# A change to a kernel

A Trainium2 kernel in Tile. Each change is traced through the code before it is run; then its result is given, and at the end why.

## The inputs

From the reference program:

~~~python
kernel_name = 'mk_gnn_resnorm_d1_gnn_r8_82d4e1'
~~~

The reference program's inputs, by name, type and shape:

~~~text
x: float32 [12500, 128]
src: int32 [200000]
dst: int32 [200000]
edge_attr_42: float32 [200000, 42]
edge_weight: float32 [200000]
node_vec: float32 [12500]
L0_gnn_w_rel1: float32 [10, 128, 128]
L0_gnn_root1: float32 [128, 128]
L0_gnn_b1: float32 [128]
L0_gnn_w_rel2: float32 [10, 128, 128]
L0_gnn_root2: float32 [128, 128]
L0_gnn_b2: float32 [128]
~~~

## The kernel

This version passes the check below. Parts that the changes do not touch are left out, as marked.

~~~python
from contextlib import ExitStack
import concourse.bass as bass
import concourse.tile as tile
from concourse import bass_isa, mybir
from concourse.bass import ds
from concourse.masks import make_identity
from concourse._compat import with_exitstack
F32 = mybir.dt.float32
BF16 = mybir.dt.bfloat16
I32 = mybir.dt.int32
AF = mybir.ActivationFunctionType
ALU = mybir.AluOpType
AX = mybir.AxisListType
PSUM = bass.MemoryType.PSUM
# ... lines 15 to 17 left out
P = 128
NREL = 10
EMB = 16
RS = 32
WN = 12
KW = NREL * WN
WZ = 48
WMAX = 120
SPREAD = 128
G = 16
QB = 4
# ... lines 29 to 39 left out
YB = 512
RN = 2 * YB
RW = RN + WMAX
RT = 11
# ... lines 44 to 58 left out
def rgcn_resnorm_kernel(ctx: ExitStack, tc: tile.TileContext, x, src, dst, attr, w_rel1, root1, b1,
# ... lines 60 to 74 left out
    assert lap in starts
# ... lines 76 to 87 left out
    assert STEP * E == P * N and C == P and E % GT == 0 and 0 < HALF < P and NT % CT and parts[-1][1] > 1
    assert all(s % P == 0 for s in starts)
    assert all(done_after(k) * STEP + OFF < starts[k] + RN for k in range(NBLK) if done_after(k) < NT)
    assert all(N <= starts[k] + RN for k in range(NBLK) if done_after(k) == NT)
# ... lines 92 to 96 left out
    ER = RT * P
    assert NR <= P and T0 <= 2 * CT and ER < 2048 and 2048 * LOW <= 1 << 24
    epochs = []
    for k in range(K0, K1 + 1):
        r = max(0, -(-(QB * (finished_in(k) + READY) - T0) // RT))
        assert r < NR and (not epochs or epochs[-1][1] < r)
# ... lines 103 to 109 left out
    for k, a, b in rows_of:
        f = starts[k + 1] / N
        groups.append((a, b, min(ER, int(ER * (1 - f) + 4.25 * (ER * f * (1 - f)) ** 0.5) + 1), ER * (1 - f),
                       SIGMAS ** 2 * ER * f * (1 - f)))
        mean += [ER * (1 - f)] * (b - a)
        var += [ER * f * (1 - f)] * (b - a)
    cap_of = [cap for a, b, cap, *_ in groups for _ in range(a, b)]
    def extents(a, b, base):
        to, at = [], base
        for r in range(a, b):
            m, d = sum(mean[a:r]), (SIGMAS ** 2 * sum(var[a:r])) ** 0.5
            e, g = sum(mean[a:r + 1]), (SIGMAS ** 2 * sum(var[a:r + 1])) ** 0.5
            to.append((max(base, int(base + m - d) - 1), int(base + e + g) + 3))
        return to
# ... lines 124 to 129 left out
    def nodes_at(u, at):
        a, b = rows_at(u, at)
        return STEP * (T0 + RT * a) - OFF, min(N - 1, STEP * (T0 + RT * (b + 1)) + OFF + WN)
    sections, slots, extent = [], 0, [{}, {}]
# ... lines 134 to 146 left out
        slots = -(-slots // P) * P
# ... lines 148 to 150 left out
    def floor_of(t):
        return starts[sum(done_after(k) <= t for k in range(NBLK - 1))]
# ... lines 153 to 156 left out
    def width2(u):
        w = row_width(rows_at(u, extent[u >= UX])[1])
        assert w <= WMAX
# ... lines 160 to 175 left out
    gpool = fast.enter_context(tc.tile_pool(name="gpool", bufs=GB))
    dpool = fast.enter_context(tc.tile_pool(name="dpool", bufs=OB))
    first_layer = ExitStack()
    ps_z = first_layer.enter_context(tc.tile_pool(name="ps_z", bufs=5, space=PSUM))
# ... lines 180 to 190 left out
    def rows_from(to, a, c, left, n):
# ... lines 192 to 194 left out
        nc.sync.dma_start(to[:full, :n], bass.AP(a.tensor, a.offset + c * CE - left, [[P, full], [1, n]]))
        if last:
            m = n
            nc.sync.dma_start(to[full:p, :m], bass.AP(a.tensor, a.offset + E - P - left, [[P, 1], [1, m]]))
# ... lines 199 to 210 left out
        t0 = max(0, c * CT - shift)
# ... lines 212 to 216 left out
    def to_edges(to, at, c):
        pt, t0, p = at
        return early(c, nc.vector.tensor_copy(to[:, t0:t0 + p], pt[:, :p]))
# ... lines 220 to 251 left out
    nc.vector.tensor_scalar(riota, iota[:, :NREL], -1.0, float(NREL), op0=ALU.mult, op1=ALU.add)
    bank = ps_c.tile([P, YB], F32, name="bank")
    at = [0]
    def in_bank(n):
        at[0] += n
        assert at[0] <= YB
# ... lines 258 to 266 left out
    first = float(chunk_rows(NCH - 1) * P) - 0.5
# ... lines 268 to 283 left out
    def places():
# ... lines 285 to 289 left out
        for size in (YB, P):
# ... lines 291 to 294 left out
            if size == YB:
                early(0, nc.vector.tensor_scalar(lows, lows, float(YB // P), None, op0=ALU.mult))
        early(0, nc.vector.tensor_scalar(lows, lows, float(P), None, op0=ALU.mult))
        early(0, nc.vector.tensor_scalar(b_f, off, float(OFF), -float(OFF), op0=ALU.min, op1=ALU.max))
# ... lines 299 to 301 left out
        early(0, nc.vector.tensor_scalar(b_i, b_f, 0.0, float(N - 1), op0=ALU.max, op1=ALU.min))
        early(0, nc.vector.tensor_scalar(b_i, b_i, RN - 1, None, op0=ALU.bitwise_and))
        nc.vector.tensor_tensor(off, off, off, op=ALU.mult)
        nc.vector.tensor_scalar(off, off, float(OFF) ** 2 + 0.5, None, op0=ALU.is_gt)
# ... lines 306 to 311 left out
    some = keep.tile([P, 1], F32, name="some")
    def more(to, r, by):
        nc.vector.tensor_scalar(some, place, r - 0.5, float(by), op0=ALU.is_gt, op1=ALU.mult)
        nc.vector.tensor_tensor(to, to, some, op=ALU.add)
    def row_limits():
        nc.vector.memset(seen_below, float(starts[K0 + 1]))
        for i in range(3):
            nc.vector.memset(rooms[:, i:i + 1], float(groups[0][2 + i]))
# ... lines 320 to 329 left out
    def tile_limits():
        u = keep.tile([P, NC2], F32, name="u")
        for c in range(NC2):
            nc.vector.tensor_scalar(u[:, c:c + 1], place, float(c * P), None, op0=ALU.add)
# ... lines 334 to 336 left out
        for to, first in zip(reach_of, (low_of, high_of)):
            nc.vector.memset(to, 0.0)
            for i, t in enumerate(first):
                nc.vector.scalar_tensor_tensor(to, u, t - 0.5, to, op0=ALU.is_gt, op1=ALU.add)
# ... lines 341 to 344 left out
        for r, to in sections[1:]:
            more(first_of, r, to - was)
            was = to
        nc.vector.tensor_scalar(high, low, -1.0, float(16 * TOPN + 15), op0=ALU.mult, op1=ALU.add)
        a, b = reach_of
        nc.vector.tensor_scalar(a, a, -float(STEP * RT), float(TOPN - (STEP * T0 - OFF)), op0=ALU.mult, op1=ALU.add)
        nc.vector.tensor_scalar(b, b, float(STEP * RT), float(STEP * (T0 + RT) + OFF + WN), op0=ALU.mult, op1=ALU.add)
        nc.vector.tensor_scalar(b, b, float(N - 1), -1.0, op0=ALU.min, op1=ALU.mult)
        nc.vector.tensor_scalar(b, b, float(TOPN), None, op0=ALU.add)
# ... lines 354 to 366 left out
    def argmax(c, ty, v, p, n, pool, ri, top):
        early(c, nc.vector.tensor_reduce(top[:p], v, axis=AX.X, op=ALU.max))
        eq = pool.tile([P, n, NREL], F32, name="eq")
        nc.vector.tensor_tensor(eq[:p], v, top[:p, :, None].to_broadcast([p, n, NREL]), op=ALU.is_equal)
        nc.vector.tensor_tensor(eq[:p], eq[:p], ri[:p, None, :].to_broadcast([p, n, NREL]), op=ALU.mult)
        nc.vector.tensor_reduce(top[:p], eq[:p], axis=AX.X, op=ALU.max)
        nc.vector.tensor_scalar(ty, top[:p], -1.0, float(NREL), op0=ALU.mult, op1=ALU.add)
# ... lines 374 to 415 left out
    def keys_turned(c, got, d_f):
# ... lines 417 to 419 left out
        nc.vector.scalar_tensor_tensor(key[:p], got[1][:p], float(WN), key[:p], op0=ALU.mult, op1=ALU.add)
        return turned(key, c)
    def checked(c, d_f):
# ... lines 423 to 426 left out
        nc.vector.tensor_tensor(far[:p], d_f[:p, L + 1:], d_f[:p, :P], op=ALU.is_equal)
# ... lines 428 to 431 left out
        nc.vector.tensor_scalar(f[:p, 1:2], f[:p, 1:2], float(WN) - 0.5, None, op0=ALU.is_gt)
# ... lines 433 to 435 left out
        t0 = max(0, c * CT - 1)
# ... lines 437 to 439 left out
        t0, p, n = window_of(c)
# ... lines 441 to 447 left out
    def same(c, kh, d):
# ... lines 449 to 454 left out
        nc.vector.tensor_tensor(eq[:p], kpP[:p, None, :R].to_broadcast([p, DB, R]), fore, op=ALU.is_equal)
# ... lines 456 to 467 left out
        t0, p, n = window_of(c)
# ... lines 469 to 501 left out
        at = keys_turned(c, got, d_f)
# ... lines 503 to 515 left out
        held = [pc]
        del pc
        at = weights_turned(c, held)
# ... lines 519 to 548 left out
            nc.tensor.transpose(pt[:, t * P:t * P + h], xb[:h, t, :], ident[:h, :h])
        nc.scalar.activation(fT[:, :n], pt[:, :n], AF.Copy)
        return fT
    def summed(fT, k, l):
        n0, n, subs = block(k)
        po = ps_f.tile([P, YB], F32, name="pf")
        nc.tensor.matmul(po[:, :n], rsb[l], fT[:, :n], start=True, stop=False)
        nc.tensor.matmul(po[:, :n], ident, acc[:, n0:n0 + n], start=False, stop=True)
        return shifted(po, k, l)
    def shifted(po, k, l):
        n = block(k)[1]
        tail = {NBLK - 1: "e", NBLK - 2: "d"}.get(k, "")
        a = fin.tile([P, P if tail else YB], F32, name="a" + tail)
        nc.scalar.activation(a[:, :n], po[:, :n], AF.Identity if l else AF.Relu, bias=bsb[l])
        return a
    def block_rows(a, k, l):
        n0, n, subs = block(k)
        pr = ps_f.tile([P, 4, C], F32, name="pf")
        for t, h in subs:
            nc.tensor.transpose(pr[:h, t, :], a[:, t * P:t * P + h], ident)
        if not l:
            nc.sync.dma_start(hT[:, n0:n0 + n], a[:, :n])
            hb = fin.tile([P, 4, C], F32, name="hb")
            for p, s in spans(k):
                nc.scalar.activation(hb[:p, s], pr[:p, s], AF.Copy)
            rows_dma(hb, hD, k, True)
        return pr
    def spans(k):
        n = block(k)[1]
        return [(p, slice(a, b)) for p, a, b in ((P, 0, n // P), (n % P, n // P, -(-n // P))) if p and b > a]
    def normed(k, xb, pr):
        v = fin.tile([P, 4, C], F32, name="v")
        mv = small.tile([P, 4, 2], F32, name="mv")
        rstd = small.tile([P, 4], F32, name="rstd")
        _, n, subs = block(k)
        for p, s in spans(k):
            nc.vector.tensor_tensor(v[:p, s], pr[:p, s], xb[:p, s], op=ALU.add)
        for t, h in subs:
            st = small.tile([P, nc.vector.BN_STATS_DIM], F32, name="st")
            nc.vector.bn_stats(st[:h], v[:h, t, :])
            nc.vector.bn_aggr(mv[:h, t, :], st[:h])
        for p, s in spans(k):
            nc.scalar.activation(rstd[:p, s], mv[:p, s, 1], AF.Sqrt, bias=eps[:p])
            nc.vector.reciprocal(rstd[:p, s], rstd[:p, s])
        o = fin.tile([P, 4, C], F32, name="o")
        for t, h in subs:
            nc.vector.tensor_scalar(o[:h, t, :], v[:h, t, :], mv[:h, t, 0:1], rstd[:h, t:t + 1],
                                    op0=ALU.subtract, op1=ALU.mult)
        rows_dma(o, out, k, True)
    HELD = "clamped to a node on the chip"
    def cleared(l, k, h):
        n0, n, _ = block(k)
        o = n0 % RN
        H = NREL // 2
        nc.scalar.activation(cc[:, l, h * H:(h + 1) * H, o:o + n], zero[:, None, :n].to_broadcast([P, H, n]), AF.Copy)
    def folded(ls, k, w):
        if block(k)[0] % RN or not k:
            return
        s, e = cc[:, ls, :, :w], cc[:, ls, :, RN:RN + w]
        nc.vector.tensor_tensor(s, s, e, op=ALU.add)
        nc.vector.memset(e, 0.0)
    def projected(k, l, last, po=None, more=True, ring=None):
        n0, n, _ = block(k)
        o = n0 % RN
        if po is None:
            po = ps_f.tile([P, YB], F32, name="pf")
        for r in range(NREL if more else 0):
            nc.tensor.matmul(po[:, :n], wsb[l][:, r, :], cc[:, l if ring is None else ring, r, o:o + n],
                             start=(r == 0), stop=False)
        w, f = last
        nc.tensor.matmul(po[:, :n], w, f[:, :n], start=not more, stop=True)
        return po
    def stored(hb, b, k):
        rows_dma(hb, XH[b][:, C:], k, True)
    def gathered(g, j, table, idx, n):
        nc.gpsimd.indirect_dma_start(out=g[:, j * C:(j + n) * C], out_offset=None, in_=table,
                                     in_offset=bass.IndirectOffsetOnAxis(ap=idx, axis=0))
# ... lines 626 to 632 stand in the diff
        if w == WN:
# ... lines 634 to 642 stand in the diff
        lims = [(lo % RN, hi % RN) if lo // RN == hi // RN else (0, RN - 1) for lo, hi in lims]
        vals = nc.values_load_multi_w_load_instructions(
            row, engines=[DVE], min_val=min(a for a, _ in lims), max_val=max(b for _, b in lims),
            skip_runtime_bounds_check_because="clamped to these nodes on the chip")[1]
        return [nc.s_assert_within(v, a, b, skip_runtime_bounds_check_because="clamped to these nodes on the chip")
                for v, (a, b) in zip(vals, lims)]
    def sum_into(ls, zp, at, off, w, shift=0):
        m = NREL * w
        if ls.stop - ls.start == 2:
            s = cc[:, :, :, ds(off, w)]
            z = zp[:, at:at + 2 * m].rearrange("c (l r n) -> c l r n", r=NREL, n=w)
        else:
            s = cc[:, ls.start, :, shift:][:, :, ds(off, w)]
            z = zp[:, at:at + m].rearrange("c (r n) -> c r n", n=w)
        nc.vector.tensor_tensor(s, s, z, op=ALU.add)
    class Later:
        def __init__(self):
            self.due = []
        def at(self, t, f):
            self.due.append((t, f))
        def run(self, t):
            while True:
                now = [d for d in self.due if d[0] <= t]
                if not now:
                    return
                for d in now:
                    self.due.remove(d)
                    d[1](t)
        def job(self, t, g, unit):
            def step(t):
                wait = next(g, None)
                if wait is not None:
                    self.at(t + wait * unit, step)
            self.at(t, step)
    ALL, ONE, TWO = slice(0, 2), slice(0, 1), slice(1, 2)
    END = 1 << 30
    def table_rows(b, a):
        n = min(2 * YB, N - a)
        h = n // P * P
        nc.scalar.dma_start(XH[b][a:a + n, :C], x[a:a + n, :])
        if h:
            nc.scalar.dma_start(XH[b][a:a + h, C:].rearrange("(t p) c -> p t c", p=P),
                                zero[:, None, :C].to_broadcast([P, h // P, C]))
        if n - h:
            nc.scalar.dma_start(XH[b][a + h:a + n, C:], zero[:n - h, :C])
    def layer_1():
        todo = Later()
        done = 0
        zps, ohs, xbs, fTs = {}, {}, {}, {}
        offs, row = None, None
        big = [k for k in range(NBLK) if block(k)[1] == YB]
        def finish(k, t):
            if k < NBLK - 2:
                todo.run(END)
            if k not in fTs:
                xbs[k] = rows_in(k)
                fTs[k] = features_in(k, 0, xbs[k])
            u = QB if t < NT else 0
            folded(ALL, k, WN)
            po = [projected(k, 0, (rsb[0], fTs[k]))]
            both = starts[k + 1] > bounds(T0)[0] if k + 1 < NBLK else True
            reused = starts[k] + RN < N
            assert not reused or t + 7 * u <= (starts[k] + RN - OFF - WN) // STEP
            def rows_out(_):
                a = po.pop()
                a = fin_a.setdefault(k, shifted(a, k, 0))
                pr = ps_f.tile([P, 4, C], F32, name="pf")
                n0, n, subs = block(k)
                for i, h in subs:
                    nc.tensor.transpose(pr[:h, i, :], a[:, i * P:i * P + h], ident)
                po.append(pr)
            def rows_kept(_):
                pr = po.pop()
                hb = fin.tile([P, 4, C], F32, name="hb")
                for p, s in spans(k):
                    nc.scalar.activation(hb[:p, s], pr[:p, s], AF.Copy)
                rows_dma(hb, hD, k, True)
                if k <= K1:
                    first = 0 if k <= K0 else (k - K0) % 2
                    stored(hb, first, k)
                    if k < K1:
                        assert k <= K0 or t >= first_seen[k - 1]
                        when = t + 8 * QB if k < K0 else first_seen[k] + 2 * QB
                        todo_late.append((when, lambda t: stored(hb, 1 - first, k)))
            def second(_):
# ... lines 728 to 739 left out
            if k < NBLK - 1:
                todo.at(t + (9 if k >= NBLK - 3 else 3) * u, second)
                todo.at(t + (9 if k >= NBLK - 3 else 5) * u, second_kept)
            else:
                todo.run(t)
                todo.run(END)
                todo.at(t, second)
# ... lines 747 to 786 left out
        for p in range(-AHEAD, NPT + BEHIND):
            if p + AHEAD < NPT:
                t0, n = parts[p + AHEAD]
                ohs[p + AHEAD] = ones(keyE[:, t0:t0 + n], iotaP, n, WN)
            if 0 <= p + AHEAD - 1 < NPT:
                t0, n = parts[p + AHEAD - 1]
                for j in reversed(range(n)):
                    weighted(ohs[p + AHEAD - 1], j, KW, wE[:, t0 + j:t0 + j + 1])
# ... lines 795 to 797 left out
            if p < NPT:
                t0, n = parts[p]
                plain = t0 + n <= T0
                if not plain or p % 2 == 0:
                    g = gpool.tile([P, GQ * C], F32, name="g")
                slot = [p % 2 * QB + j if plain else 2 * j for j in range(n)]
# ... lines 804 to 810 left out
                made = (g, ohs.pop(p), slot)
# ... lines 812 to 814 left out
            def products(g, oh, slot):
                t0, n = parts[p]
                zps[p] = [ps_z.tile([P, YB], F32, name="zp") for _ in range(0, n, 2)]
                for j in range(n):
                    i = t0 + j
                    zp, a = zps[p][j // 2], j % 2 * 2 * KW
                    for l in (0, 1) if i >= T0 else (0,):
                        nc.tensor.matmul(zp[:, a + l * KW:a + (l + 1) * KW], g[:, (slot[j] + l) * C:(slot[j] + l + 1) * C],
                                         oh[:, j * KW:(j + 1) * KW], start=True, stop=True)
            def sums():
# ... lines 825 to 835 left out
                for j in range(n):
                    i = t0 + j
                    sum_into(ALL if i >= T0 else ONE, zps[q][j // 2], j % 2 * 2 * KW, offs[i % G], WN)
                del zps[q]
# ... lines 840 to 854 left out
        assert not todo_late and not jobs.due
# ... lines 856 to 882 left out
    ps_m = fast.enter_context(tc.tile_pool(name="ps_m", bufs=1, space=PSUM))
    ps_y = fast.enter_context(tc.tile_pool(name="ps_y", bufs=3, space=PSUM))
# ... lines 885 to 889 left out
    nc.vector.tensor_scalar(spread, columns[:, :NREL], float(SPREAD), None, op0=ALU.mult)
    mask = ps_m.tile([P, 3 * YB], I32, name="go")
    iotaM = mask[:, P + ER - KW:P + ER].bitcast(F32)
    nc.vector.tensor_copy(iotaM, columns[:, :KW])
    tables = {WN: iotaM}
    packed = comp.tile([P, -(-NT2 // P), 2 * P], F32, name="packed")
    def brought_together(ready, first):
        EW = P + ER
        spans_ = {}
        at = 0
        for name, m in (("A", EW), ("X", EW), ("Y", EW), ("K", ER), ("S", ER), ("V", ER), ("Z", P)):
# ... lines 901 to 904 left out
        skip = flat[:NR, at:at + ER // 2].bitcast(BF16)
        turn = flat[:, at + ER // 2:at + ER].bitcast(BF16)
        below = flat[:, EW + P:EW + P + ER // 2].bitcast(BF16)
        at += ER
        real = E - (NT - RT) * P
        nc.vector.memset(Si[:, real:], -1)
        for to, a, o in ((Si, src, 0), (A[:, P:], CN, 0), (K, KD, L)):
            whole = NR - 1 if to is Si else NR
            for r, n in ((0, NR // 16 * 16), (NR // 16 * 16, whole - NR // 16 * 16)):
                nc.sync.dma_start(to[r:r + n], bass.AP(a.tensor, a.offset + o + (T0 + r * RT) * P, [[ER, n], [1, ER]]))
            if whole < NR:
                nc.sync.dma_start(to[whole:NR, :real], bass.AP(a.tensor, a.offset + o + (NT - RT) * P, [[ER, 1], [1, real]]))
        tri, wide = flat[:, at:at + P], flat[:, at + P:at + P + NREL * WZ].rearrange("p (r n) -> p r n", n=WZ)
        assert at + P + NREL * WZ <= NREL * RW
        yield 1
        nc.vector.tensor_tensor(wide, spread[:, :, None].to_broadcast([P, NREL, WZ]),
                                columns[:, None, :WZ].to_broadcast([P, NREL, WZ]), op=ALU.add)
# ... lines 922 to 926 left out
        yield 1
        nc.scalar.activation(A[:, :P], zero[:NR, :P], AF.Copy)
        nc.scalar.activation(X[:, :P], zero[:NR, :P], AF.Copy)
        nc.scalar.activation(Y[:, :P], zero[:NR, :P], AF.Copy)
        none = iotaM[:NR, 0:1].to_broadcast([NR, ER])
        nc.vector.scalar_tensor_tensor(skip, Si, seen_below[:NR], none, op0=ALU.is_lt, op1=ALU.add)
        for a in range(0, RT, 4):
            pt = ps_f.tile([P, YB], F32, name="pf")
            n = min(RT - a, 4)
            for j in range(n):
                nc.tensor.matmul(pt[:, j * P:j * P + NR], skip[:, (a + j) * P:(a + j + 1) * P], identb[:NR, :NR],
                                 start=True, stop=True)
            for j in range(n):
                nc.scalar.activation(turn[:, (a + j) * P:(a + j) * P + NR], pt[:, j * P:j * P + NR], AF.Copy)
        nc.vector.scalar_tensor_tensor(V, Si, seen_below[:NR], none, op0=ALU.is_ge, op1=ALU.add)
        yield 1
        before = mask[:NR, :ER].bitcast(F32)
        for j in range(RT):
            for a in range(0, ER, YB):
                lo, hi = max(a, j * P), min(a + YB, ER)
                if lo < hi:
                    nc.tensor.matmul(before[:, lo:hi], turn[:, j * P:j * P + NR], below[:, lo - j * P:hi - j * P],
                                     start=(j == 0), stop=((j + 1) * P >= hi))
            if j in (1, 4):
                yield 1
        nc.vector.scalar_tensor_tensor(A[:, P:], Si, 128.0, A[:, P:], op0=ALU.mult, op1=ALU.add)
        nc.vector.scalar_tensor_tensor(K, K, low[:NR], none, op0=ALU.subtract, op1=ALU.max)
        f = comp.tile([P, 4], F32, name="fB")
        nc.vector.tensor_scalar(f[:NR, 0:1], before[:, ER - 1:], -1.0, float(ER), op0=ALU.mult, op1=ALU.add)
        nc.vector.tensor_tensor(f[:NR, 1:2], f[:NR, 0:1], rooms[:NR, 1:2], op=ALU.subtract)
        nc.vector.tensor_copy(f[:NR, 2:3], rooms[:NR, 2:3])
        po = ps_f.tile([P, YB], F32, name="pf")
        nc.tensor.matmul(po[:NR, :3], tri[:NR, :NR], f[:NR, :3], start=True, stop=True)
        nc.vector.scalar_tensor_tensor(before, before, float(LOW), K, op0=ALU.mult, op1=ALU.add)
        yield 1
        nc.vector.tensor_tensor(f[:NR, 1:3], f[:NR, 1:3], po[:NR, 1:3], op=ALU.add)
        nc.vector.tensor_tensor(f[:NR, 1:2], f[:NR, 1:2], f[:NR, 1:2], op=ALU.mult)
        nc.vector.tensor_tensor(f[:NR, 1:2], f[:NR, 1:2], f[:NR, 2:3], op=ALU.is_gt)
        nc.vector.tensor_tensor(fl[:NR], fl[:NR], f[:NR, 1:2], op=ALU.max)
        nc.vector.tensor_tensor(f[:NR, 2:3], f[:NR, 0:1], rooms[:NR, 0:1], op=ALU.is_gt)
        nc.vector.tensor_tensor(fl[:NR], fl[:NR], f[:NR, 2:3], op=ALU.max)
        start = comp.tile([P, 4], I32, name="start")
        nc.vector.tensor_tensor(start[:NR, 0:1], po[:NR, 0:1], first_of[:NR], op=ALU.add)
        nc.vector.tensor_scalar(start[:NR, 1:2], start[:NR, 0:1], P - 1, None, op0=ALU.bitwise_and)
        nc.vector.tensor_scalar(start[:NR, 2:3], start[:NR, 0:1], 7, None, op0=ALU.arith_shift_right)
        nc.vector.tensor_scalar(f[:NR, 2:3], start[:NR, 1:2], -float(LOW), float(P * LOW), op0=ALU.mult, op1=ALU.add)
        nc.vector.tensor_copy(f[:NR, 3:4], start[:NR, 2:3])
        d0, d1 = X.bitcast(I32), Y.bitcast(I32)
        nc.vector.scalar_tensor_tensor(d0[:, P:], before, f[:NR, 2:3], V, op0=ALU.add, op1=ALU.mult)
        yield 1
        go, gl = mask[:NR, :EW - KW], Z.bitcast(I32)
        assert 64 < KW < P
        for s in range(11):
            m = 1 << s
            l = P - m
            near = s < 7 and l < KW
            nc.vector.tensor_scalar(go, d0[:, KW:], LOW << s, None, op0=ALU.bitwise_and)
            if near:
                nc.vector.tensor_scalar(gl[:, l:KW], d0[:, l:KW], LOW << s, None, op0=ALU.bitwise_and)
                nc.vector.scalar_tensor_tensor(d1[:, l:KW], gl[:, l:KW], 0.5, d0[:, l:KW], op0=ALU.is_lt, op1=ALU.mult)
            elif s >= 7:
                nc.vector.tensor_copy(d1[:, :KW], d0[:, :KW])
            nc.vector.scalar_tensor_tensor(d1[:, KW:], go, 0.5, d0[:, KW:], op0=ALU.is_lt, op1=ALU.mult)
            yield 1
            c = max(m, KW)
            for to, a in ((d1, d0), (A, A)):
                if near:
                    nc.vector.copy_predicated(to[:, l - m:KW - m], gl[:, l:KW], a[:, l:KW])
                nc.vector.copy_predicated(to[:, c - m:EW - m], go[:, c - KW:], a[:, c:])
            d0, d1 = d1, d0
            yield 1
        far = 3 * EW
        v = flat[:NR, far:far + EW]
        for a, b, t in ((0, KW, gl[:, :KW]), (KW, EW, go)):
            q = t.bitcast(F32)
            nc.vector.tensor_scalar(t, d0[:, a:b], LOW - 1, None, op0=ALU.bitwise_and)
            nc.vector.tensor_scalar(q, t, -1.0, high[:NR], op0=ALU.mult, op1=ALU.add)
# ... lines 1004 to 1015 stand in the diff
        both = bass.AP(A.tensor, A.offset, [A.ap[0], [far, 2], [1, EW]])
        def put(i, c):
            u0, u1 = c * P, min(NT2, c * P + P) - 1
# ... lines 1019 to 1025 stand in the diff
            hot = hots[i % 2]
            nc.vector.tensor_tensor(hot[:, :m], columns[:NR, None, :].to_broadcast([NR, m, P]),
                                    qc[:NR, :m, None].to_broadcast([NR, m, P]), op=ALU.is_equal)
            pp = ps_f.tile([P, YB], F32, name="pf")
            for j in range(m):
                nc.tensor.matmul(pp[:p, :2 * P], hot[:, j, :p], both[:, :, j * P:(j + 1) * P], start=(j == 0), stop=(j == m - 1))
            nc.scalar.activation(packed[:p, c], pp[:p, :2 * P], AF.Copy)
        put(0, first[0])
        yield 1
        head = listed(first[0])
        for i, c in enumerate(first[1:]):
            put(i + 1, c)
            next(head, None)
            yield 1
        for _ in head:
            yield 1
        ready.add(first[0])
        for a in range(0, NREL * RW, YB):
            m = min(NREL * RW - a, YB)
            nc.scalar.activation(flat[:, a:a + m], zero[:, :m], AF.Copy)
            if a // YB % 8 == 7:
                yield 1
        ready.add("ring")
        for c in first[1:]:
            yield from listed(c)
            ready.add(c)
    def listed(c):
        u0 = c * P
        p = min(P, NT2 - u0)
        la, lk = packed[:, c, :P], packed[:, c, P:]
        li = comp.tile([P, P], I32, name="li")
        s_f = comp.tile([P, P], F32, name="bs_f")
        nc.vector.tensor_copy(li[:p], la[:p])
        si = comp.tile([P, P], I32, name="si")
        nc.vector.tensor_scalar(si[:p], li[:p], 7, None, op0=ALU.arith_shift_right)
        nc.vector.tensor_scalar(s_f[:p], si[:p], float(N - 1), None, op0=ALU.min)
        ps = ps_f.tile([P, YB], F32, name="pf")
        nc.tensor.transpose(ps[:, :p], s_f[:p], ident[:p, :p])
        ki = comp.tile([P, P], I32, name="ki")
        dn = comp.tile([P, P], F32, name="dn")
        nc.vector.tensor_copy(ki[:p], lk[:p])
        nc.vector.tensor_scalar(si[:p], ki[:p], 4, None, op0=ALU.arith_shift_right)
        b = comp.tile([P, 4], F32, name="bB")
        bi = comp.tile([P, 1], I32, name="biB")
        def by_tile(to, vals):
            nc.vector.memset(to, float(vals[0]))
            for i in range(1, p):
                if vals[i] != vals[i - 1]:
                    nc.vector.tensor_scalar(b[:, 3:4], place, i - 0.5, float(vals[i] - vals[i - 1]), op0=ALU.is_gt, op1=ALU.mult)
                    nc.vector.tensor_tensor(to, to, b[:, 3:4], op=ALU.add)
        nc.vector.tensor_reduce(b[:p, 0:1], si[:p], axis=AX.X, op=ALU.max)
        nc.vector.tensor_scalar(b[:p, 0:1], b[:p, 0:1], reach_of[1][:p, c:c + 1], reach_of[0][:p, c:c + 1],
                                op0=ALU.max, op1=ALU.min)
        nc.vector.tensor_scalar(bi[:p], b[:p, 0:1], -1.0, float(TOPN), op0=ALU.mult, op1=ALU.add)
        nc.vector.tensor_scalar(bi[:p], bi[:p], RN - 1, None, op0=ALU.bitwise_and)
        nc.scalar.dma_start(rowB[:, u0:u0 + p], bi[:p])
        nc.vector.tensor_scalar(ki[:p], ki[:p], 15, None, op0=ALU.bitwise_and)
        nc.vector.tensor_scalar(b[:p, 1:2], b[:p, 0:1], float(15 * SPREAD), None, op0=ALU.add)
        nc.vector.tensor_scalar(dn[:p], si[:p], -1.0, b[:p, 1:2], op0=ALU.mult, op1=ALU.add)
        key = comp.tile([P, P], F32, name="keyb")
        nc.vector.scalar_tensor_tensor(key[:p], ki[:p], -float(SPREAD), dn[:p], op0=ALU.mult, op1=ALU.add)
        yield 1
        nc.vector.tensor_copy(idxB[:, u0:u0 + p], ps[:, :p])
        pk = ps_f.tile([P, YB], F32, name="pf")
        nc.tensor.transpose(pk[:, :p], key[:p], ident[:p, :p])
        v = comp.tile([P, P], F32, name="vB")
        nc.vector.tensor_scalar(v[:p], la[:p], 0.5, None, op0=ALU.is_gt)
        nc.vector.tensor_tensor(dn[:p], dn[:p], v[:p], op=ALU.mult)
        nc.vector.tensor_reduce(b[:p, 1:2], dn[:p], axis=AX.X, op=ALU.max)
        by_tile(b[:, 2:3], [15 * SPREAD + width2(u) - 0.5 for u in range(u0, u0 + p)])
        nc.vector.tensor_tensor(b[:p, 1:2], b[:p, 1:2], b[:p, 2:3], op=ALU.is_gt)
        nc.vector.tensor_tensor(fl[:p], fl[:p], b[:p, 1:2], op=ALU.max)
        nc.vector.tensor_scalar(li[:p], li[:p], P - 1, None, op0=ALU.bitwise_and)
        w = comp.tile([P, P], F32, name="wb")
        nc.vector.tensor_scalar(w[:p], li[:p], 1.0, None, op0=ALU.max)
        nc.vector.reciprocal(w[:p], w[:p])
        nc.vector.tensor_tensor(w[:p], w[:p], v[:p], op=ALU.mult)
# ... lines 1103 to 1115 left out
    def layer_2():
        def units(a, b):
            u, r = a, []
            while u < b:
# ... lines 1120 to 1123 left out
                r.append([(True, u, n, min(WZ, w - c), c, w) for c in range(0, w, WZ)])
# ... lines 1125 to 1127 left out
        bunches = [(0, False, t, min(QB, T0 - t), WN, 0, WN) for t in range(0, T0, QB)]
        def work(us):
            return sum(n * (w * (NREL + 7) + 100) for _, _, n, w, _, _ in us)
        def taken_in_turns(mean):
            rest = [list(walk) for walk in walks]
            order = []
            while sum(us[0][2] for us in order) < LEAD:
                order.append(rest[0].pop(0))
            end = []
            while sum(us[0][2] for us in end) < LAST:
# ... lines 1138 to 1151 left out
        bunches += [(l,) + b for l, us in order for b in us]
        NB = len(bunches)
        issued = [0]
        for l, second, t0, n, w, c, _ in bunches:
            issued.append(issued[-1] + (0 if c else n))
        NG = issued[-1]
        def reach(b):
            _, second, t0, n, _, _, w = b
            r = [(bounds2 if second else bounds)(t) for t in range(t0, t0 + n)]
            return min(lo for lo, _ in r), max(hi for _, hi in r) + w
        reaches = [reach(b) for b in bunches]
        edge = STEP * (T0 + RT * SPLIT)
        shared = edge - OFF, edge + OFF + WN
# ... lines 1165 to 1169 left out
        walk_of, clear = [], []
        for l in range(2):
            for a, b in zip(ends[l], ends[l][1:]):
                assert 0 < b - a <= YB and a // RN == (b - 1) // RN
                ranges[-1].append((a, b - a))
                walk_of.append(l)
                clear.append(a + RN < (shared[1], N)[l] + WMAX)
        NB2 = len(ranges[-1])
        partial = walk_of.index(1)
        final = partial - 1
        assert ranges[-1][final][0] + ranges[-1][final][1] == shared[1]
        def done_at(k):
            n0, n = ranges[-1][k]
            return 1 + max(p for p, b in enumerate(bunches) if b[0] == walk_of[k] and (reaches[p][0] < n0 + n))
        def free_until(k):
            n0 = ranges[-1][k][0]
            p = next((p for p, b in enumerate(bunches) if b[0] == walk_of[k] and reaches[p][1] > n0 + RN), NB)
            return issued[p]
        todo, jobs = Later(), Later()
        xbs, fTs = {}, {}
        turn_of = [[k for k in range(NB2) if walk_of[k] == l] for l in range(2)]
        def fetched(k):
            if k in fTs:
                return
            n0, n, subs = block(k)
            tail = "e" if walk_of[k] or k == final else ""
            if k != partial:
                assert k != final or partial in ended
                xbs[k] = (comp if tail else fin).tile([P, 4, C], F32, name="xb" + tail)
                rows_dma(xbs[k], x, k, False)
            fTs[k] = (comp if tail else fin).tile([P, 4 * P], F32, name="fT" + tail)
            nc.sync.dma_start(fTs[k][:, :n], T2[:, n0:n0 + n])
        def finish(k, i):
            todo.run(END)
            fetched(k)
            ring = 1 - walk_of[k]
            n0, n, subs = block(k)
            u = (1 if n > YB * 5 // 8 else 0.7) if i < NG else 0
            folded(slice(ring, ring + 1), k, max([b[6] for b, (lo, hi) in zip(bunches, reaches)
                                                  if b[0] == walk_of[k] and lo < n0 < hi] + [WN]))
            po = [projected(k, 1, (ident, fTs[k]), ring=ring)]
            following = turn_of[walk_of[k]]
            if k == partial:
                following = turn_of[1][1:2]
            else:
                following = following[following.index(k) + 1:][:1]
            if k == NB2 - 1:
                following = [final]
            elif following == [final]:
                following = []
            def turn(_):
                a = fin.tile([P, YB], F32, name="a")
                nc.scalar.activation(a[:, :n], po.pop()[:, :n], AF.Copy)
                if k == partial:
                    nc.sync.dma_start(T2[:, n0:n0 + n], a[:, :n])
                    fetched(following[0])
                    return
                pr = ps_f.tile([P, 4, C], F32, name="pf")
                for b, h in subs:
                    nc.tensor.transpose(pr[:h, b, :], a[:, b * P:b * P + h], ident)
                po.append(pr)
            def norm(_):
                normed(k, xbs[k], po.pop())
                if following:
                    fetched(following[0])
            by = free_until(k) if clear[k] else END
            assert i < by, (k, i, by)
            todo.at(min(i + 6 * u, by), turn)
            if clear[k]:
                todo.at(min(i + 8 * u, by), lambda i: cleared(ring, k, 0))
                todo.at(min(i + 12 * u, by), lambda i: cleared(ring, k, 1))
            if k != partial:
                todo.at(i + 10 * u, norm)
        fetched(0)
        fetched(partial)
        due = sorted((done_at(k), k) for k in range(NB2))
        ended = set()
# ... lines 1247 to 1253 stand in the diff
        jobs.job(0, brought_together(ready, wanted), QB)
        made = 0
        for p in range(-AH, NB + BE):
            if p + AH < NB:
# ... lines 1258 to 1264 stand in the diff
                    weighted(ohs[p + AH - 1], j, NREL * w, (wB if second else wE)[:, t0 + j:t0 + j + 1])
            if p == -AH:
# ... lines 1267 to 1276 stand in the diff
                            g = gpool.tile([P, GQ * C], F32, name="g")
                        gs[second, t0 + j] = g, made % GQ
                        made += 1
                        idx = (idxB if second else idxE)[:, t0 + j:t0 + j + 1]
                        gathered(g, gs[second, t0 + j][1], hD, idx, 1)
                m = NREL * w
                for j in range(n):
                    gt, b = gs[second, t0 + j]
                    nc.tensor.matmul(zp[:, j * m:(j + 1) * m], gt[:, b * C:(b + 1) * C], oh[:, j * m:(j + 1) * m],
                                     start=True, stop=True)
                    if c + w == whole:
                        del gs[second, t0 + j], gt
                i = issued[p + 1]
            if flag is None and i >= NG - 8 * QB:
# ... lines 1291 to 1298 stand in the diff
                    t = t0 + j
                    if (second, t) not in offs:
                        if second:
                            m = min(GB2, (UX, NT2)[l] - t)
                            assert {t // P, (t + m - 1) // P} <= ready
                            vals = offsets(rowB[:, t:t + m], t, m, bounds2)
                        else:
                            m = min(GB2, T0 - t)
                            if t % CT == 0:
                                row = rows_.tile([1, CT], I32, name="row")
                                nc.scalar.dma_start(row, b_i[t // CT:t // CT + 1, :])
                            vals = offsets(row[:, t % CT:t % CT + m], t, m, bounds)
                        offs = {k: v for k, v in offs.items() if k[0] and (k[1] >= UX) != l}
                        offs.update({(second, t + d): v for d, v in enumerate(vals)})
                    ring = 1 - l
                    sum_into(slice(ring, ring + 1), zps[q], j * NREL * w, offs[second, t], w, c)
                del zps[q]
            while due and due[0][0] <= q + 1 and (i >= busy or i >= NG or clear[due[0][1]] and i + 2 >= free_until(due[0][1])):
                k = due.pop(0)[1]
                finish(k, i)
                ended.add(k)
                busy = i + (13 if block(k)[1] > YB * 5 // 8 else 9)
            todo.run(i)
        done = len(ended)
        todo.run(END)
        assert not jobs.due and done == NB2
        return nc.values_load_multi_w_load_instructions(
            flag_i[0:1, 0:1], min_val=0, max_val=1, skip_runtime_bounds_check_because=HELD)[1][0]
    flag = layer_2()
    in_order.close()
    fast.close()
    gp = ctx.enter_context(tc.tile_pool(name="gp", bufs=2))
    ga = ctx.enter_context(tc.tile_pool(name="ga", bufs=1))
    gps = ctx.enter_context(tc.tile_pool(name="gps", bufs=1, space=PSUM))
    acc = ga.tile([P, NPAD], F32, name="acc")
    def window(b0, k):
        return nc.s_assert_within(b0 + k * W, 0, N - 1, skip_runtime_bounds_check_because=(
            "a tile's last window starts at or before its greatest node"))
    def relations(ty, dt):
        o = gp.tile([P, RS], dt, name="rel" + ("b" if dt == BF16 else "f"))
        nc.vector.tensor_scalar(o, iota[:, :RS], ty, None, op0=ALU.is_equal)
        return o
    def each_tile(before, stages):
        with tc.For_i(0, E, GT) as e:
            d_i = gp.tile([P, 1], I32, name="gd_i")
            nc.sync.dma_start(d_i[:GT], dst[ds(e, GT)].rearrange("(e o) -> e o", o=1))
            a = gp.tile([P, 1, D], F32, name="ga")
            nc.sync.dma_start(a[:GT, 0], attr[ds(e, GT), :])
            ty = gp.tile([P, 1], F32, name="gty")
            nc.vector.memset(ty, 0.0)
            argmax(2, ty[:GT], a[:GT, :, EMB:EMB + NREL], GT, 1, gp, riota,
                   gp.tile([P, 1], F32, name="gtop"))
            d = gp.tile([P, 1], F32, name="gd")
            mx = gp.tile([P, 2], F32, name="gmx")
            nc.vector.memset(d, -1.0)
            nc.vector.memset(mx[:, 1:2], -float(FAR))
            nc.vector.tensor_copy(d[:GT], d_i[:GT])
            nc.vector.tensor_copy(mx[:, 0:1], d)
            nc.vector.tensor_scalar(mx[:GT, 1:2], d[:GT], -1.0, None, op0=ALU.mult)
            gm = gp.tile([P, 2], F32, name="gm")
            nc.gpsimd.partition_all_reduce(gm, mx, P, bass_isa.ReduceOp.max)
            base = gp.tile([P, 1], F32, name="gbase")
            nc.vector.tensor_scalar(base, gm[:, 1:2], -1.0, 0.0, op0=ALU.mult, op1=ALU.max)
            nc.vector.tensor_scalar(base, base, float(N - 1), None, op0=ALU.min)
            bw = gp.tile([P, 2], I32, name="gbw")
            nc.vector.tensor_copy(bw[:, 0:1], base)
            nc.vector.tensor_tensor(d, d, base, op=ALU.subtract)
            span = gp.tile([P, 1], F32, name="gspan")
            nc.vector.tensor_tensor(span, gm[:, 0:1], base, op=ALU.subtract)
            nc.vector.tensor_scalar(span, span, 0.0, float(N - 1), op0=ALU.max, op1=ALU.min)
            nc.vector.tensor_copy(bw[:, 1:2], span)
            nc.vector.tensor_scalar(bw[:, 1:2], bw[:, 1:2], 7, None, op0=ALU.arith_shift_right)
            nc.vector.tensor_scalar(bw[:, 1:2], bw[:, 1:2], 1.0, None, op0=ALU.add)
            state = before(e, ty)
            nw = nc.values_load(bw[0:1, 1:2], min_val=1, max_val=-(-N // W), skip_runtime_bounds_check_because=HELD)
            b0 = nc.values_load(bw[0:1, 0:1], engines=[DVE, SP], min_val=0, max_val=N - 1,
                                skip_runtime_bounds_check_because=HELD)
            for body, after in stages:
                dw = gp.tile([P, 1], F32, name="gdw")
                nc.vector.tensor_copy(dw, d)
                with tc.For_i(0, nw, 1) as k:
                    body(dw, state, window(b0, k))
                    nc.vector.tensor_scalar(dw, dw, -float(W), None, op0=ALU.add)
                if after:
                    state = after(state)
    def g_count(d, rel, off):
        oh = gp.tile([P, W], BF16, name="gohb")
        nc.vector.tensor_scalar(oh, iota, d, None, op0=ALU.is_equal)
# ... lines 1387 to 1406 left out
    def g_look(d, st, off):
# ... lines 1408 to 1414 left out
        nc.vector.scalar_tensor_tensor(junk, iota, d, pl, op0=ALU.is_equal, op1=ALU.mult, accum_out=part)
        nc.vector.tensor_tensor(v, v, part, op=ALU.add)
    def g_messages(l):
        def messages(st):
# ... lines 1419 to 1422 left out
            for r in range(NREL):
                vr = gp.tile([P, 1], F32, name="gvr")
                nc.vector.tensor_scalar(vr, ty, float(r), v, op0=ALU.is_equal, op1=ALU.mult)
# ... lines 1426 to 1436 left out
    def g_add(d, ms, off):
        oh = gp.tile([P, W], F32, name="gohf")
        nc.vector.tensor_scalar(oh, iota, d, None, op0=ALU.is_equal)
# ... lines 1440 to 1475 left out
~~~

## The check

Each version is built for the chip and then run in the instruction-level simulator with its race detector on. The run must end, and the outputs must be finite and agree with the reference within bounds. A version can fail by a data race, a semaphore race, a deadlock, NaN or inf, wrong values, a read of memory that it has not written, or a refusal by the build. The simulator fills memory that was never written with NaN and refuses most reads of bytes that still belong to an earlier tile. Tile gives a tile its slot at its first write; tiles of one tag take their slots in the order in which the code first writes them, while other ready work may be reordered; a deadlock over slots is found when the kernel is built.

## Change 1, to the kernel above

~~~diff
--- before.py
+++ after.py
@@ -626,7 +626,7 @@
     def weighted(oh, j, m, w):
         s = oh[:, j * m:(j + 1) * m]
         nc.scalar.activation(s, s, AF.Copy, scale=w)
-    def ones(keys, cols, n, w):
+    def ones(keys, cols, n, w, c=0):
         oh = dpool.tile([P, YB], F32, name="oh")
         m = NREL * w
         o = oh[:, :n * m]
@@ -634,9 +634,14 @@
             nc.vector.tensor_tensor(o.rearrange("p (t m) -> p t m", m=m), cols[:, None, :m].to_broadcast([P, n, m]),
                                     keys[:, :, None].to_broadcast([P, n, m]), op=ALU.is_equal)
         else:
-            nc.vector.tensor_tensor(o.rearrange("p (t r n) -> p t r n", r=NREL, n=w),
-                                    cols[:, None, :, :w].to_broadcast([P, n, NREL, w]),
-                                    keys[:, :, None, None].to_broadcast([P, n, NREL, w]), op=ALU.is_equal)
+            to = o.rearrange("p (t r n) -> p t r n", r=NREL, n=w)
+            a = cols[:, None, :, :w].to_broadcast([P, n, NREL, w])
+            b = keys[:, :, None, None].to_broadcast([P, n, NREL, w])
+            if c:
+                assert n == 1
+                nc.vector.scalar_tensor_tensor(to[:, 0], a[:, 0], float(c), b[:, 0], op0=ALU.add, op1=ALU.is_equal)
+            else:
+                nc.vector.tensor_tensor(to, a, b, op=ALU.is_equal)
         return oh
     def offsets(row, t0, n, limits):
         lims = [limits(t0 + j) for j in range(n)]
@@ -1004,12 +1009,9 @@
             nc.vector.scalar_tensor_tensor(v[:, a:b], d0[:, a:b], 0.5, q, op0=ALU.is_gt, op1=ALU.mult)
         nc.vector.scalar_tensor_tensor(A, d0, 0.5, A, op0=ALU.is_gt, op1=ALU.mult)
         yield 1
-        for c in range(0, WMAX, WZ):
-            w = min(WZ, WMAX - c)
-            t = mask[:, c * NREL:(c + w) * NREL].bitcast(F32).rearrange("p (r n) -> p r n", n=w)
-            nc.vector.tensor_scalar(t, wide[:, :, :w], float(c), None, op0=ALU.add)
-            tables[c, WZ] = t
-        assert WMAX * NREL <= ER
+        assert WZ * NREL <= YB
+        tables[WZ] = mask[:, :WZ * NREL].bitcast(F32).rearrange("p (r n) -> p r n", n=WZ)
+        nc.vector.tensor_copy(tables[WZ], wide)
         n = -(-NT2 // P)
         assert sorted(first) == list(range(n))
         hots = [t[:, :EW].rearrange("r (c t) -> r c t", t=P) for t in (X, Y)]
@@ -1019,7 +1021,7 @@
             p = u1 + 1 - u0
             m = max(-(-(P - 1 + cap_of[r]) // P) for r in range(rows_at(u0, extent[u0 >= UX])[0], rows_at(u1, extent[u1 >= UX])[1] + 1))
             assert m * P <= EW
-            o = WMAX * NREL + i * (EW // P)
+            o = WZ * NREL + i * (EW // P)
             assert o + EW // P <= EW - KW
             qc = mask[:, o:o + EW // P].bitcast(F32)
             nc.vector.tensor_scalar(qc[:NR, :m], columns[:NR, :m], f[:NR, 3:4], -float(u0), op0=ALU.add, op1=ALU.add)
@@ -1247,7 +1249,8 @@
         busy = 0
         flag = None
         gs, ohs, zps, offs = {}, {}, {}, {}
-        AH, BE = 4, 2
+        AH, BE = 4, 3
+        plain = sum(not b[1] for b in bunches)
         i = 0
         ready = set()
         wanted = list(dict.fromkeys(c for _, second, t0, n, *_ in bunches if second for c in (t0 // P, (t0 + n - 1) // P)))
@@ -1258,7 +1261,7 @@
                 l, second, t0, n, w, c, _ = bunches[p + AH]
                 keys = keyB if second else keyE
                 assert not second or {t0 // P, (t0 + n - 1) // P} <= ready
-                ohs[p + AH] = ones(keys[:, t0:t0 + n], tables[(c, WZ) if second else WN], n, w)
+                ohs[p + AH] = ones(keys[:, t0:t0 + n], tables[WZ if second else WN], n, w, c)
             if 0 <= p + AH - 1 < NB:
                 l, second, t0, n, w, c, _ = bunches[p + AH - 1]
                 for j in reversed(range(n)):
@@ -1267,10 +1270,16 @@
                 jobs.run(0)
             if p < 0:
                 continue
+            five = p >= plain and "ring" in ready
             if p < NB:
                 l, second, t0, n, w, c, whole = bunches[p]
                 oh = ohs.pop(p)
-                zp = zps[p] = ps_y.tile([P, YB], F32, name="zp")
+                if p % 5 > 2 and five:
+                    b = p % 5 - 2
+                    zp = mask[:, b * YB:(b + 1) * YB].bitcast(F32)
+                else:
+                    zp = ps_y.tile([P, YB], F32, name="zp")
+                zps[p] = zp
                 if not c:
                     for j in range(n):
                         if made % GQ == 0:
@@ -1291,8 +1300,8 @@
                 flagged()
                 flag = 0
             jobs.run(i)
-            q = p - BE
-            if q >= 0:
+            q = p - (BE if five else BE - 1)
+            if q in zps:
                 l, second, t0, n, w, c, whole = bunches[q]
                 assert not l or "ring" in ready
                 for j in range(n):
~~~

### Trace

1. The hunks in order.
 - `ones` gains `c`. For c>0 it uses one `scalar_tensor_tensor` on DVE instead of `tensor_tensor`.
 - The per-c tables in `mask` become one `tables[WZ]`, filled by `tensor_copy` from `wide`.
 - `qc` moves from column `WMAX * NREL` to `WZ * NREL` of `mask`.
 - `BE` goes from 2 to 3, and `plain` counts the first-kind bunches.
 - The `ones` call passes `tables[WZ]` and `c`.
 - `five` is added; for p % 5 of 3 or 4 `zp` is a bank of `mask`, otherwise a `ps_y` tile.
 - `q` is p-3 or p-2, guarded by `if q in zps`.

2. `ones`. Is `(cols + c) == key` the old comparison? The old table held `wide + c`, compared by `is_equal`. The new instruction computes the same fp32 sum of small integers and then compares, so the values match. With c>0 the first chunk of that unit had w=48, so m=480 and `o` has n*480 of 512 columns; n is therefore 1 and the assert holds. `to[:, 0]`, `a[:, 0]` and `b[:, 0]` are each [P, 10, w]. The PSUM input is only the table, while keys and `oh` are SBUF. The Trainium skill's PSUM page allows one PSUM tensor input to a Vector instruction, so this is legal.

3. `tables[WZ]`. It covers columns 0..479 of `mask`, inside bank 0, as fp32 [P,10,48]. `wide` has that shape. Who wrote it? `tensor_tensor(wide, spread..., columns...)` after the first yield, on all 128 partitions, and the ring zeroing of `flat` comes only after `put` and `head`, so the copy precedes it in code order and Tile orders the overwrite. Bank 0 earlier held `go`, whose last reads are DVE instructions before the copy (the `q` and `v` loop). The lookup happens only with the chunk in `ready`, set after this assignment. Closed.

4. `qc`. ER=11*128=1408, EW=1536, EW//P=12. For i=0 the columns are 480..491; i=2 gives 504..515, across a bank edge. It is a DVE write and DVE reads, and `go` already spans three banks in one Vector instruction; the Advanced page says one instruction may read several banks. There is no overlap with 0..479, and the assert bounds the last one below 1416. All `put` calls come before `ready.add("ring")`.

5. `mask` banks as `zp`. p%5=3 gives b=1, columns 512..1023; p%5=4 gives b=2, columns 1024..1535. Does bank 2 destroy something live? `iotaM` is columns 1416..1535, which is `tables[WN]` and the source of `none`. `tables[WN]` serves bunches with second false. `bunches` starts with all of those, then the second ones, so they have index below `plain`. With `five`, p >= plain, so `ones(p + AH)` concerns only second bunches, and plain matmuls have read `oh`, not `iotaM`. `none` is last used before the shift loop of `brought_together`, long before "ring". `before`, `go` and `qc` are dead by "ring" also. The printed part of `listed`, which continues after "ring", does not name `mask`; its lines 1103 to 1115 are left out. Tile tracks old readers of `mask` against the PE writes. Closed on the printed lines.

6. Bank collisions. DVE reads the table in bank 0 while PE writes banks 1 or 2: different banks. In bank 1, PE writes and the DVE `sum_into` share the tile `mask`, so Tile orders them. Each matmul has `start=True, stop=True`; `first_mm` clears only bits and no sum is accumulated across them, so groups j within a bank lose nothing. An offset of `b * YB`, a bank's start, plus at most 512 columns stays in one bank.

7. Steady state slots. In a cycle with `five`, writes at p precede the sum of p-3 in the same trip. For p=5k the three previous `ps_y` tiles are p-3, p-4, p-5; it takes p-5's slot, summed in trip p-2. For 5k+1 the previous are p-1, p-4, p-5, again p-5; for 5k+2 they are p-1, p-2, p-5. Mask banks return after five trips too, also summed in p-2. No waiting on later code.

8. The switch. Let F be the first trip with `five`. In trip F-1, q=F-3. In trip F, q=F-3 again; it is deleted, so `if q in zps` skips it. F+1 sums F-2, and so on: none lost or doubled. Slots: if F%5 is 0 or 1, tile F+1 takes F-2's slot, and F-2's sum is written later in trip F+1. Can that block for ever? The PE matmul of F+1 waits for the DVE sum of F-2. That sum needs matmul F-2, its offsets and `cc`, none of them behind matmul F+1. DVE work ahead of it (`ones` of F+5, issued before) waits on old `oh` slots; GPSIMD gathers are independent. So there is no cycle by dependency. For F%5 of 2, 3 or 4 the slot needed was already summed. Whether the `in_order` context forces a global order is in left-out lines; F itself cannot be formed here.

9. Effects of the larger lag. `due` uses q+1, so `finish` still follows the sums it needs; in trip F q repeats and nothing is early. `finish` comes up to one trip later, and `assert i < by` may be tighter by one trip's issues; the ring has 1024 columns against blocks of at most 512, and the exact `ranges` are left out. `cleared` is forced by `by`, before the sum of the first bunch that wraps, which now is later still; that ordering only loosens.

10. Ends. The loop runs to p=NB+2, with `five` true, q=NB-1; then i=NG lets every remaining `due` run, so `done == NB2` follows. For p >= NB `zp` is not made, and early q<0 are not in `zps`. `offs` loads move together with q. Space: no new PSUM tile; `mask` already had three banks.

11. Weighing. The riskiest new access is the bank 2 matmul over `iotaM`, closed by `five = p >= plain and "ring" in ready`. The remaining doubts are slot order at the switch and the assertion on `by`, neither shown to fail. The forecast is a pass.

Verdict before the run: it passes the check (chance of passing: 76 in 100).

### Result

The version passed the check. It also gave the right result on a Trainium2 chip.

## Why change 1 passed

A near version deadlocked:

~~~text
DeadlockException: Deadlock detected!
Tile zp_19801 (needed by I-19815, InstMatmult from kernel.py::1293) is waiting for a slot of tag 'zp' (without tag= or offset=, a tile's tag is its name) of pool 'ps_y' (bufs=3); all of that tag's slots are held by zp_19664, zp_19717, zp_19747.
Tile g_20408 (needed by I-20411, InstDMACopy from kernel.py::624) is waiting for a slot of tag 'g' (without tag= or offset=, a tile's tag is its name) of pool 'gpool' (bufs=7); all of that tag's slots are held by g_19802, g_19905, g_19981, g_20057, g_20133, g_20221, g_20327.
If the tiles on a line above must be live at the same time, raise bufs= for their tag or give some of them another tag.
[cut]
~~~

From that version to this one:

~~~diff
--- before.py
+++ after.py
@@ -1271,8 +1271,9 @@
             if p < 0:
                 continue
+            five = p >= plain and "ring" in ready
             if p < NB:
                 l, second, t0, n, w, c, whole = bunches[p]
                 oh = ohs.pop(p)
-                if p % 5 > 2 and p >= plain and "ring" in ready:
+                if p % 5 > 2 and five:
                     b = p % 5 - 2
                     zp = mask[:, b * YB:(b + 1) * YB].bitcast(F32)
@@ -1300,6 +1301,6 @@
                 flag = 0
             jobs.run(i)
-            q = p - BE
-            if q >= 0:
+            q = p - (BE if five else BE - 1)
+            if q in zps:
                 l, second, t0, n, w, c, whole = bunches[q]
                 assert not l or "ring" in ready
~~~

The easiest place to break is the lag between the matmuls into `zp` and `sum_into` in the trips where every `zp` comes from `ps_y`, which has `bufs=3`. `q = p - (BE if five else BE - 1)` keeps the lag at 2 there. Trip p then takes the slot of p-3, whose sum was written in trip p-1.

The near version used `q = p - BE`, a lag of 3, on every trip, while only trips with `five` could use the `mask` banks. Without `five`, tile p is a fourth live tile, and the sum that frees p-3 is written later in the same trip, after `jobs.run(i)`. Its message fits: `zp_19801`, needed by an InstMatmult, waits while `zp_19664`, `zp_19717` and `zp_19747` hold all three slots. The `g` line is likely a follow-on, since gathers wait for blocked matmuls to release `g`.

The closing edge is likely a job: its PE work comes after the blocked matmul, and DVE work that needs it comes before the freeing sum. For example, the `before` matmuls precede `f`'s reads of `before` in one job step. The message does not name that pair.

With `five`, two of every five tiles lie in `mask`, so a `ps_y` slot returns after five trips, past the sum at lag 3. The slot rule comes from the message; the counts come from the code.

The trace in hindsight. The forecast was right. Steps 7 and 8 decided it; step 7's slot counts recount correctly. Step 8 never says why the lag must be 2 before `five`. It concludes "So there is no cycle by dependency" after naming only `ones` as DVE work ahead of the sum. That is false as a derivation: `jobs.run(i)` stands between the matmul and the sum and can place waiting PE and DVE work there. Its remark that "GPSIMD gathers are independent" is too strong as well: a gather into a reused `g` tile waits for the matmuls that read the earlier tile. Its count is also short: for F%5 of 0, trip F+2 likewise takes F-1's slot before F-1's sum, besides F+1 taking F-2's. The pass settles that the actual switch built without deadlock and that `assert i < by` held. F itself is not printed. Steps 8 and 9 rested partly on left-out lines (`in_order`, `ranges`).

To carry over. When a change lengthens the lag between producing and consuming a rotating PSUM tile, count live tiles against `bufs` separately before, at and after the switch to extra buffers. Include the job work written between the producer and the consumer that frees the slot.
